# Rebalancing Scalar and Vector work: softmax row sums, the v2 PSUM evacuation and the place of the row max in the Vector step

A Trainium2 kernel in raw Bass, reviewed for correctness before it was run.

## The reference

~~~python
import numpy as np
import jax
import jax.numpy as jnp
def _softmax(x, axis=-1):
    return jax.nn.softmax(x, axis=axis)
def _gelu(x):
    return jax.nn.gelu(x, approximate=True)
def _silu(x):
    return jax.nn.silu(x)
def _sigmoid(x):
    return jax.nn.sigmoid(x)
def _layernorm(x, axis=-1, eps=1e-05):
    m = jnp.mean(x, axis=axis, keepdims=True)
    v = jnp.var(x, axis=axis, keepdims=True)
    return (x - m) / jnp.sqrt(v + eps)
def _scatter_add(tgt, idx, src, axis=0):
    return tgt.at[idx].add(src)
def _segment_sum(src, seg, n):
    return jax.ops.segment_sum(src, seg, n)
kernel_name = 'mk_xattn_seq_d1_seqx_r4_cb2151'
def setup_inputs(seed: int=0):
    np.random.seed(seed)
    _w = jnp.asarray
    def _rec_inputs():
        import jax
        import jax.numpy as jnp
        _rk = jax.random.key(seed)
        x = -0.0002928 + 1 * jax.random.normal(jax.random.fold_in(_rk, 1), (128, 128, 256), jnp.float32)
        _lenS = 128 - jax.random.randint(jax.random.fold_in(_rk, 7), (128,), 0, max(1, 128 // 4) + 1, jnp.int32)
        _lenS2 = 128 - jax.random.randint(jax.random.fold_in(_rk, 8), (128,), 0, max(1, 128 // 4) + 1, jnp.int32)
        _ctx_1024P = jax.random.normal(jax.random.fold_in(_rk, 11), (128, 16, 256), jnp.float32)
        _ctx_1024c = jax.random.dirichlet(jax.random.fold_in(_rk, 511), 0.3 * jnp.ones((16,), jnp.float32), (128, 128))
        _ctx_1024t = jnp.einsum('bsk,bkd->bsd', _ctx_1024c, _ctx_1024P)
        _ctx_1024t = _ctx_1024t * jax.lax.rsqrt(jnp.mean(jnp.square(_ctx_1024t)) + 1e-12) * 0.953939
        ctx_1024 = -0.00232552 + 0.998121 * (_ctx_1024t + 0.3 * jax.random.normal(jax.random.fold_in(_rk, 611), (128, 128, 256), jnp.float32))
        return (x, ctx_1024)
    x, ctx_1024 = _rec_inputs()
    def _L0_xattn_setup():
        import jax, jax.numpy as jnp
        import numpy as np
        B, N, M, D, H = (2, 512, 77, 256, 16)
        DH = D // H
        SCALE = DH ** (-0.5)
        EPS = 1e-05
        def _round_ste(x):
            return x + jax.lax.stop_gradient(jnp.round(x) - x)
        def _fq(x, delta, zp, n_bits):
            xi = _round_ste(x / delta) + zp
            xq = jnp.clip(xi, 0.0, 2.0 ** n_bits - 1.0)
            return (xq - zp) * delta
        def _ln(x, g, b):
            mu = jnp.mean(x, -1, keepdims=True)
            var = jnp.var(x, -1, keepdims=True)
            return (x - mu) * jax.lax.rsqrt(var + EPS) * g + b
        def _attn(x, ctx, wq, wk, wv, wo, bo, dq, dk, dv, dw):
            b, n, _ = x.shape
            m = ctx.shape[1]
            q = (x @ wq).reshape(b, n, H, DH).transpose(0, 2, 1, 3)
            k = (ctx @ wk).reshape(b, m, H, DH).transpose(0, 2, 1, 3)
            v = (ctx @ wv).reshape(b, m, H, DH).transpose(0, 2, 1, 3)
            sim = jnp.einsum('bhid,bhjd->bhij', _fq(q, dq, 128.0, 8), _fq(k, dk, 128.0, 8)) * SCALE
            attn = jax.nn.softmax(sim, axis=-1)
            out = jnp.einsum('bhij,bhjd->bhid', _fq(attn, dw, 0.0, 8), _fq(v, dv, 128.0, 8))
            out = out.transpose(0, 2, 1, 3).reshape(b, n, D)
            return out @ wo + bo
        key = jax.random.key(seed)
        ks = jax.random.split(key, 16)
        w = lambda k, s: jax.random.normal(k, s, jnp.float32) * 0.02
        d = lambda v: jnp.full((1,), v, jnp.float32)
        return {'x': jax.random.normal(ks[0], (B, N, D), jnp.float32), 'context': jax.random.normal(ks[1], (B, M, D), jnp.float32), 'ln1_g': jnp.ones((D,), jnp.float32), 'ln1_b': jnp.zeros((D,), jnp.float32), 'ln2_g': jnp.ones((D,), jnp.float32), 'ln2_b': jnp.zeros((D,), jnp.float32), 'ln3_g': jnp.ones((D,), jnp.float32), 'ln3_b': jnp.zeros((D,), jnp.float32), 'a1_wq': w(ks[2], (D, D)), 'a1_wk': w(ks[3], (D, D)), 'a1_wv': w(ks[4], (D, D)), 'a1_wo': w(ks[5], (D, D)), 'a1_bo': jnp.zeros((D,), jnp.float32), 'a2_wq': w(ks[6], (D, D)), 'a2_wk': w(ks[7], (D, D)), 'a2_wv': w(ks[8], (D, D)), 'a2_wo': w(ks[9], (D, D)), 'a2_bo': jnp.zeros((D,), jnp.float32), 'ff_w1': w(ks[10], (D, 8 * D)), 'ff_b1': jnp.zeros((8 * D,), jnp.float32), 'ff_w2': w(ks[11], (4 * D, D)), 'ff_b2': jnp.zeros((D,), jnp.float32), 'd_q1': d(0.02), 'd_k1': d(0.02), 'd_v1': d(0.02), 'd_w1': d(1.0 / 255.0), 'd_q2': d(0.02), 'd_k2': d(0.02), 'd_v2': d(0.02), 'd_w2': d(1.0 / 255.0)}
    _L0_xattn_all = _L0_xattn_setup()
    _L0_xattn_in = {k: v for k, v in _L0_xattn_all.items() if k in ('ln1_g', 'ln1_b', 'ln2_g', 'ln2_b', 'ln3_g', 'ln3_b', 'a1_wq', 'a1_wk', 'a1_wv', 'a1_wo', 'a1_bo', 'a2_wq', 'a2_wk', 'a2_wv', 'a2_wo', 'a2_bo', 'ff_w1', 'ff_b1', 'ff_w2', 'ff_b2', 'd_q1', 'd_k1', 'd_v1', 'd_w1', 'd_q2', 'd_k2', 'd_v2', 'd_w2')}
    del _L0_xattn_all
    return {'x': x, 'ctx_1024': ctx_1024, 'L0_xattn_ln1_g': _L0_xattn_in['ln1_g'], 'L0_xattn_ln1_b': _L0_xattn_in['ln1_b'], 'L0_xattn_ln2_g': _L0_xattn_in['ln2_g'], 'L0_xattn_ln2_b': _L0_xattn_in['ln2_b'], 'L0_xattn_ln3_g': _L0_xattn_in['ln3_g'], 'L0_xattn_ln3_b': _L0_xattn_in['ln3_b'], 'L0_xattn_a1_wq': _L0_xattn_in['a1_wq'], 'L0_xattn_a1_wk': _L0_xattn_in['a1_wk'], 'L0_xattn_a1_wv': _L0_xattn_in['a1_wv'], 'L0_xattn_a1_wo': _L0_xattn_in['a1_wo'], 'L0_xattn_a1_bo': _L0_xattn_in['a1_bo'], 'L0_xattn_a2_wq': _L0_xattn_in['a2_wq'], 'L0_xattn_a2_wk': _L0_xattn_in['a2_wk'], 'L0_xattn_a2_wv': _L0_xattn_in['a2_wv'], 'L0_xattn_a2_wo': _L0_xattn_in['a2_wo'], 'L0_xattn_a2_bo': _L0_xattn_in['a2_bo'], 'L0_xattn_ff_w1': _L0_xattn_in['ff_w1'], 'L0_xattn_ff_b1': _L0_xattn_in['ff_b1'], 'L0_xattn_ff_w2': _L0_xattn_in['ff_w2'], 'L0_xattn_ff_b2': _L0_xattn_in['ff_b2'], 'L0_xattn_d_q1': _L0_xattn_in['d_q1'], 'L0_xattn_d_k1': _L0_xattn_in['d_k1'], 'L0_xattn_d_v1': _L0_xattn_in['d_v1'], 'L0_xattn_d_w1': _L0_xattn_in['d_w1'], 'L0_xattn_d_q2': _L0_xattn_in['d_q2'], 'L0_xattn_d_k2': _L0_xattn_in['d_k2'], 'L0_xattn_d_v2': _L0_xattn_in['d_v2'], 'L0_xattn_d_w2': _L0_xattn_in['d_w2']}
def reference(x, ctx_1024, L0_xattn_ln1_g, L0_xattn_ln1_b, L0_xattn_ln2_g, L0_xattn_ln2_b, L0_xattn_ln3_g, L0_xattn_ln3_b, L0_xattn_a1_wq, L0_xattn_a1_wk, L0_xattn_a1_wv, L0_xattn_a1_wo, L0_xattn_a1_bo, L0_xattn_a2_wq, L0_xattn_a2_wk, L0_xattn_a2_wv, L0_xattn_a2_wo, L0_xattn_a2_bo, L0_xattn_ff_w1, L0_xattn_ff_b1, L0_xattn_ff_w2, L0_xattn_ff_b2, L0_xattn_d_q1, L0_xattn_d_k1, L0_xattn_d_v1, L0_xattn_d_w1, L0_xattn_d_q2, L0_xattn_d_k2, L0_xattn_d_v2, L0_xattn_d_w2):
    import jax
    import jax.numpy as jnp
    def _L0_xattn_ref(x, context, ln1_g, ln1_b, ln2_g, ln2_b, ln3_g, ln3_b, a1_wq, a1_wk, a1_wv, a1_wo, a1_bo, a2_wq, a2_wk, a2_wv, a2_wo, a2_bo, ff_w1, ff_b1, ff_w2, ff_b2, d_q1, d_k1, d_v1, d_w1, d_q2, d_k2, d_v2, d_w2):
        import jax, jax.numpy as jnp
        import numpy as np
        B, N, M, D, H = (2, 512, 77, 256, 16)
        DH = D // H
        SCALE = DH ** (-0.5)
        EPS = 1e-05
        def _round_ste(x):
            return x + jax.lax.stop_gradient(jnp.round(x) - x)
        def _fq(x, delta, zp, n_bits):
            xi = _round_ste(x / delta) + zp
            xq = jnp.clip(xi, 0.0, 2.0 ** n_bits - 1.0)
            return (xq - zp) * delta
        def _ln(x, g, b):
            mu = jnp.mean(x, -1, keepdims=True)
            var = jnp.var(x, -1, keepdims=True)
            return (x - mu) * jax.lax.rsqrt(var + EPS) * g + b
        def _attn(x, ctx, wq, wk, wv, wo, bo, dq, dk, dv, dw):
            b, n, _ = x.shape
            m = ctx.shape[1]
            q = (x @ wq).reshape(b, n, H, DH).transpose(0, 2, 1, 3)
            k = (ctx @ wk).reshape(b, m, H, DH).transpose(0, 2, 1, 3)
            v = (ctx @ wv).reshape(b, m, H, DH).transpose(0, 2, 1, 3)
            sim = jnp.einsum('bhid,bhjd->bhij', _fq(q, dq, 128.0, 8), _fq(k, dk, 128.0, 8)) * SCALE
            attn = jax.nn.softmax(sim, axis=-1)
            out = jnp.einsum('bhij,bhjd->bhid', _fq(attn, dw, 0.0, 8), _fq(v, dv, 128.0, 8))
            out = out.transpose(0, 2, 1, 3).reshape(b, n, D)
            return out @ wo + bo
        h1 = _ln(x, ln1_g, ln1_b)
        x = _attn(h1, h1, a1_wq, a1_wk, a1_wv, a1_wo, a1_bo, d_q1, d_k1, d_v1, d_w1) + x
        h2 = _ln(x, ln2_g, ln2_b)
        x = _attn(h2, context, a2_wq, a2_wk, a2_wv, a2_wo, a2_bo, d_q2, d_k2, d_v2, d_w2) + x
        h3 = _ln(x, ln3_g, ln3_b)
        hg = h3 @ ff_w1 + ff_b1
        a, g = jnp.split(hg, 2, axis=-1)
        x = a * jax.nn.gelu(g, approximate=False) @ ff_w2 + ff_b2 + x
        return x
    x = _L0_xattn_ref(x, ctx_1024, L0_xattn_ln1_g, L0_xattn_ln1_b, L0_xattn_ln2_g, L0_xattn_ln2_b, L0_xattn_ln3_g, L0_xattn_ln3_b, L0_xattn_a1_wq, L0_xattn_a1_wk, L0_xattn_a1_wv, L0_xattn_a1_wo, L0_xattn_a1_bo, L0_xattn_a2_wq, L0_xattn_a2_wk, L0_xattn_a2_wv, L0_xattn_a2_wo, L0_xattn_a2_bo, L0_xattn_ff_w1, L0_xattn_ff_b1, L0_xattn_ff_w2, L0_xattn_ff_b2, L0_xattn_d_q1, L0_xattn_d_k1, L0_xattn_d_v1, L0_xattn_d_w1, L0_xattn_d_q2, L0_xattn_d_k2, L0_xattn_d_v2, L0_xattn_d_w2)
    return x
_drawn_inputs = setup_inputs
def setup_inputs(seed=0):
    import zlib
    import numpy as np
    out = dict(_drawn_inputs(seed))
    spreads = {'L0_xattn_ln1_g': (1.0, 0.6),
     'L0_xattn_ln1_b': (0.0, 0.8),
     'L0_xattn_ln2_g': (1.0, 0.6),
     'L0_xattn_ln2_b': (0.0, 2.0),
     'L0_xattn_ln3_g': (1.0, 0.6),
     'L0_xattn_ln3_b': (0.0, 0.8),
     'L0_xattn_a1_bo': (0.0, 0.1),
     'L0_xattn_a2_bo': (0.0, 0.1),
     'L0_xattn_ff_b1': (0.0, 0.469),
     'L0_xattn_ff_b2': (0.0, 0.1)}
    factors = {'L0_xattn_a1_wq': 8.0,
     'L0_xattn_a1_wk': 8.0,
     'L0_xattn_a1_wv': 4.178,
     'L0_xattn_a1_wo': 4.123,
     'L0_xattn_a2_wq': 8.0,
     'L0_xattn_a2_wk': 8.0}
    for name, (base, spread) in spreads.items():
        noise = np.random.default_rng([zlib.crc32(name.encode()), seed]).standard_normal(out[name].shape)
        drawn = base * np.exp(spread * noise) if base else spread * noise
        out[name] = jnp.asarray(drawn.astype(out[name].dtype))
    for name, factor in factors.items():
        out[name] = (out[name] * factor).astype(out[name].dtype)
    return out
~~~

## The kernel before

This version passed the check below.

Parts that the change does not touch are left out, as marked.

~~~python
from contextlib import ExitStack
import concourse.bass as bass
from concourse import mybir
F32, F32R, BF16, F16 = mybir.dt.float32, mybir.dt.float32r, mybir.dt.bfloat16, mybir.dt.float16
I8, U8, U16, I32 = mybir.dt.int8, mybir.dt.uint8, mybir.dt.uint16, mybir.dt.int32
ALU = mybir.AluOpType
ACT = mybir.ActivationFunctionType
AX = mybir.AxisListType
P = 128
NB, D, H = 128, 256, 16
DH = D // H
C = D // P
GS = 4
TOK = GS * P
NG = NB // GS
FF = 4 * D
FB = FF // P
EPS = 1e-5
SCALE = DH ** -0.5
FP16_1024 = 0x6400
STEPS = 16
LOOP = 10
ACT_SUMS = (1, 1, 2, 1, 1, 1, 0, 1, 0, 1, 0, 1, 0, 1, 1, 1)
JOBS = [
    [("ctxT", 0), ("ctxT", 1), ("down", 2), ("wo2", 2)],
    [("k2", 0), ("down", 3)],
    [("k2", 1), ("wo2", 3), ("v2", 0)],
    [("v2", 1)],
    [("ln2T", 0), ("ln2T", 1), ("wo1", 0)],
    [("ln3T", 0), ("ln3T", 1), ("q2", 0), ("q2", 1)],
    [("gate", 0), ("gate", 1)],
    [("wo1", 1), ("up", 0), ("up", 1), ("ln1T", 0), ("ln1T", 1)],
    [("q1", 0), ("gate", 2), ("gate", 3)],
    [("wo1", 2), ("up", 2), ("up", 3)],
    [("q1", 1), ("gate", 4), ("gate", 5)],
    [("wo1", 3), ("up", 4), ("up", 5)],
    [("k1", 0), ("gate", 6), ("gate", 7)],
    [("up", 6), ("up", 7), ("k1", 1)],
    [("v1", 0), ("down", 0), ("wo2", 0)],
    [("v1", 1), ("down", 1), ("wo2", 1)],
]
FIRST_FULL = 3
def group_of(kind, arg):
    if kind in ("ln1T", "q1", "k1", "v1"):
        return 1
    if kind == "wo1":
        return 0
    if kind in ("ctxT", "k2", "v2", "ln2T", "q2"):
        return -1
    if kind == "wo2":
        return -1 if arg < 2 else -2
    if kind == "down":
        return -2 if arg < 2 else -3
    return -2
class Iteration:
    def __init__(self, i, like):
        self.i, self.like = i, like
        self.jobs = {}
        for step in JOBS:
            for kind, arg in step:
                if 0 <= like + group_of(kind, arg) < NG:
                    self.jobs[kind, arg] = len(self.jobs)
    def has(self, offset):
        return 0 <= self.like + offset < NG
    def step_jobs(self, t):
        return [j for j in JOBS[t] if j in self.jobs]
    def jobs_before(self):
# ... lines 68 to 71 left out
        full = len(Iteration(FIRST_FULL, FIRST_FULL).jobs)
        if self.like < NG - 1:
            return (self.i - FIRST_FULL) * full + before
        return (NG - 1 - FIRST_FULL) * full + before + sum(len(Iteration(k, k).jobs) for k in range(NG - 1, self.like))
    def job(self, kind, arg):
        return self.jobs_before() + self.jobs[kind, arg]
    def bank(self, kind, arg):
        return self.jobs[kind, arg] % 2
    def has_duo(self, t):
        return self.has(0) if t < STEPS // 2 else self.has(-1)
    def duo(self, t):
        if self.like == 0:
            return t
        if self.like == NG:
            return STEPS * (NG - 1) + t
        return self.i * STEPS + (t - STEPS // 2)
    def earlier(self):
        return Iteration(self.i - 1, self.like - 1)
    def ahead(self, t):
        return (self, t) if t < STEPS else (Iteration(self.i + 1, self.like + 1), t - STEPS)
    def back(self, t):
        return (self, t) if t >= 0 else (self.earlier(), t + STEPS)
def build(nc, a, out):
    ctx = ExitStack()
    with ctx:
        def sb(name, shape, dt):
            return ctx.enter_context(nc.sbuf_tensor(name, shape, dt))
        def sem(name):
            return ctx.enter_context(nc.semaphore(name))
        def split(name, shape):
            return sb(name + "_hi", shape, F32R), sb(name + "_lo", shape, F32R)
        W = {k: split(k, [P, C, D]) for k in ("q1", "k1", "v1", "wo1", "q2", "k2", "v2", "wo2")}
# ... lines 104 to 151 left out
        S = ctx.enter_context(nc.psum_tensor("S", [P, 4, 512], F32))
        pT = ctx.enter_context(nc.psum_tensor("pT", [P, 1024], BF16))
        O = ctx.enter_context(nc.psum_tensor("O", [P, 512], F32))
        L = [ctx.enter_context(nc.psum_tensor(f"L{b}", [P, 512], F32)) for b in range(2)]
        par_in = sem("par_in"); w_in = sem("w_in"); const_done = sem("const_done"); const_pool = sem("const_pool")
        par_done = sem("par_done"); w_raw_used = sem("w_raw_used"); w_step = sem("w_step")
        x_in = sem("x_in"); ctx_in = sem("ctx_in"); xr_in = sem("xr_in"); out_done = sem("out_done")
        job_done = sem("job_done")
        emptied = [sem(f"emptied{b}") for b in range(2)]
        scores_done = sem("scores_done"); turned = sem("turned"); pv_done = sem("pv_done")
        max_done = sem("max_done"); shift_done = sem("shift_done"); exp_done = sem("exp_done")
# ... lines 163 to 170 left out
        qk_cast = [sem(f"qk_cast{s}") for s in (1, 2)]
        v_cast = [sem(f"v_cast{s}") for s in (1, 2)]
        xb1_done = sem("xb1_done"); xb2_done = sem("xb2_done")
        xb3_done = sem("xb3_done")
# ... lines 175 to 179 left out
        def of_group(view, g):
            if isinstance(g, int):
                return view[g]
            return view[bass.ds(g, 1)].rearrange("o s b d -> (o s) b d")
        def wait(eng, s, value):
            if not isinstance(value, int) or value > 0:
                eng.wait_ge(s, value)
        def run(eng, body):
            for i in range(-1, FIRST_FULL):
                body(Iteration(i, i))
            with eng.Fori(FIRST_FULL, NG - 1) as i:
                body(Iteration(i, LOOP))
            for i in range(NG - 1, NG + 3):
                body(Iteration(i, i))
        def half_before(it):
            if it.like == LOOP:
                return (it.i - FIRST_FULL) * (len(it.jobs) // 2) + Iteration(FIRST_FULL, FIRST_FULL).jobs_before() // 2
            return it.jobs_before() // 2
        def wait_emptied(eng, it, kind, arg):
            eng.wait_ge(emptied[it.bank(kind, arg)], half_before(it) + it.jobs[kind, arg] // 2 + 1)
        def wait_bank(eng, it, kind, arg):
            wait(eng, emptied[it.bank(kind, arg)], half_before(it) + it.jobs[kind, arg] // 2)
        def wait_all_before(eng, it):
            for b in range(2):
                wait(eng, emptied[b], half_before(it))
        def wait_x2(eng, it):
            wait_emptied(eng, it, "wo2", 3)
            if it.bank("wo2", 2) != it.bank("wo2", 3):
                wait_emptied(eng, it, "wo2", 2)
        def unit(it, t):
            if it.like == 0:
                return t // 2
            if it.like == NG:
                return (STEPS * (NG - 1) + t) // 2
            return it.i * (STEPS // 2) + (t - STEPS // 2) // 2
        def wo_unit(it, kind, s):
            if kind == "wo1":
                return it, 2 * s
            return (it, 8 + 2 * s) if s < 2 else (it.earlier(), 8 + 2 * s)
        def cast_order(kind, arg):
            return {"q1": 0, "k1": 2, "k2": 0, "q2": 2}[kind] + arg
        block = ctx.enter_context(nc.Block())
        stage = ex[:, :, :].rearrange("p r n -> p (r n)")
        w_dram = {
            "q1": "a1_wq", "k1": "a1_wk", "v1": "a1_wv", "wo1": "a1_wo",
            "q2": "a2_wq", "k2": "a2_wk", "v2": "a2_wv", "wo2": "a2_wo",
        }
        PIECES = [["q1", "k1", "v1", "wo1"], ["q2", "k2", "v2", "wo2"], ["w1", 0], ["w1", 1], ["w2"]]
        @block.sync
        def _(sp):
            sp.sem_inc(out_done, 16)
            with nc.allow_non_contiguous_dma(reason="small parameters, once"):
                for s in range(3):
                    sp.dma_start(ln_g[:, s, :], a[f"ln{s + 1}_g"].rearrange("(c p) -> p c", p=P)).then_inc(par_in, 16)
                    sp.dma_start(ln_b[:, s, :], a[f"ln{s + 1}_b"].rearrange("(c p) -> p c", p=P)).then_inc(par_in, 16)
                for n, k in enumerate(("q1", "k1", "v1", "w1", "q2", "k2", "v2", "w2")):
                    sp.dma_start(delta[:, n:n + 1], a[f"d_{k}"].rearrange("(o n) -> o n", o=1).to_broadcast([P, 1])).then_inc(par_in, 16)
                for n, k in enumerate(("a1_bo", "a2_bo", "ff_b2")):
                    sp.dma_start(bias_row[:, n, :], a[k].rearrange("(o n) -> o n", o=1).to_broadcast([P, D])).then_inc(par_in, 16)
                sp.dma_start(ff_bias[:, :], a["ff_b1"].rearrange("(m p) -> p m", p=P)).then_inc(par_in, 16)
            for n, piece in enumerate(PIECES):
                wait(sp, w_step, n)
                if piece[0] == "w1":
                    sp.dma_start(stage, a["ff_w1"][piece[1] * P:(piece[1] + 1) * P, :]).then_inc(w_in, 64)
                elif piece[0] == "w2":
                    sp.dma_start(stage.rearrange("p (f n) -> p f n", f=FB),
                                 a["ff_w2"].rearrange("(f p) n -> p f n", p=P)).then_inc(w_in, 64)
                else:
                    for j, k in enumerate(piece):
                        sp.dma_start(stage[:, j * C * D:(j + 1) * C * D].rearrange("p (c n) -> p c n", c=C),
# ... lines 250 to 256 left out
            def body(it):
                i = it.i
                if it.has(1):
                    wait(sp, job_done, it.job("ctxT", 1) + 1 if it.has(-1) else it.jobs_before())
                    sp.sem_inc(sp_waited, 1)
                    sp.dma_start(xin[:, :, :], of_group(x_v, i + 1)).then_inc(x_in, 16)
                if it.has(-3):
                    store(it, i - 3, 1)
                if it.has(0):
                    wait(sp, job_done, it.job("ln1T", 1) + 1 if it.has(1) else it.job("ctxT", 1) + 1)
                    sp.sem_inc(sp_waited, 1)
                    sp.dma_start(xin[:, :, :], of_group(ctx_v, i)).then_inc(ctx_in, 16)
                if it.has(1):
                    if it.has(0):
                        wait_emptied(sp, it, "wo1", 3)
                        sp.sem_inc(sp_waited, 1)
                        wait_emptied(sp, it, "wo1", 2)
                    sp.sem_inc(sp_waited, 1)
                    sp.dma_start(xr[:, :, :], of_group(x_v, i + 1)).then_inc(xr_in, 16)
                if it.has(-2):
                    store(it, i - 2, 0)
            run(sp, body)
            sp.wait_ge(out_done, NG * 2 * 16 + 16)
        @block.tensor
        def _(pe):
# ... lines 282 to 308 left out
            pe.wait_ge(w_step, len(PIECES))
            def transposes(it, kind, c, src):
                for s in range(GS):
                    last = pe.transpose(L[it.bank(kind, c)][:, s * P:(s + 1) * P], src[:, s, c * P:(c + 1) * P], ident_f[:, :])
                last.then_inc(job_done, 1)
            def three_passes(dst, w, h, blocks, start_free=True):
                n = 0
# ... lines 316 to 320 left out
            def feature_job(it, kind, arg, w, m, h):
                three_passes(L[it.bank(kind, arg)][:, :], lambda x, c: W[w][x][:, c, m * P:(m + 1) * P],
                             lambda y, c: h[y][:, c, :], C).then_inc(job_done, 1)
            def token_job(it, kind, arg, w, h, blocks):
                for s in range(2):
                    tok = slice((2 * arg + s) * P, (2 * arg + s + 1) * P)
                    last = three_passes(L[it.bank(kind, arg)][:, s * D:(s + 1) * D], lambda x, c: h[x][:, c, tok],
                                        lambda y, c: W[w][y][:, c, :], blocks)
                last.then_inc(job_done, 1)
            hq, hf, yy = (hq_hi, hq_lo), (hf_hi, hf_lo), (y_hi, y_lo)
            def wait_transposed(it, kind, arg, source):
                for c in range(C):
                    if it.bank(source, c) != it.bank(kind, arg):
                        wait_emptied(pe, it, source, c)
            def job(it, kind, arg):
                i = it.i
                wait_bank(pe, it, kind, arg)
# ... lines 338 to 352 left out
                elif kind in ("v1", "v2"):
                    wait_transposed(it, kind, arg, {"v1": "ln1T", "v2": "ctxT"}[kind])
                    token_job(it, kind, arg, kind, hq, C)
                elif kind in ("gate", "up"):
                    wait_transposed(it, kind, arg, "ln3T")
                    feature_job(it, kind, arg, "w1", arg + (FB if kind == "gate" else 0), hf)
                elif kind == "down":
# ... lines 360 to 363 left out
                    three_passes(L[it.bank(kind, arg)][:, 0:D], lambda x, c: yy[x][:, c, tok],
                                 lambda y, c: W["w2"][y][:, c, :], FB).then_inc(job_done, 1)
                else:
                    src, step = wo_unit(it, kind, arg)
                    pe.wait_ge(o_lo_done, unit(src, step) + 1)
                    r = (step // 2) % 2
                    three_passes(L[it.bank(kind, arg)][:, 0:D], lambda x, c: (o_hi, o_lo)[x][:, r, c, :],
                                 lambda y, c: W[kind][y][:, c, :], C).then_inc(job_done, 1)
            def scores(it, t):
                n, att, s, hf_ = it.duo(t), t // 8, t // 2 % GS, t % 2
                wait(pe, exp_done, (n - 1) * 2)
                pe.wait_ge(qk_cast[att], (it.i - att + 1) * 4)
                for q in range(2):
# ... lines 377 to 383 left out
            def turn(it, t):
                n, r = it.duo(t), t % 2
                pe.wait_ge(norm_done, n + 1)
                wait(pe, pt_done, n)
                pair = pn[:, r, :].bitcast(BF16)
                for m in range(4):
                    last = pe.transpose(pT[:, m * P:(m + 1) * P], pair[:, m * P:(m + 1) * P], ident_b[:, :])
                last.then_inc(turned, 1)
            def pv(it, t):
                n, att, s, hf_, r = it.duo(t), t // 8, t // 2 % GS, t % 2, t % 2
                if hf_ == 0:
                    wait(pe, o_lo_done, unit(it, t))
                    pe.wait_ge(v_cast[att], (it.i - att + 1) * 2)
                    for c in range(C):
                        for par in range(2):
# ... lines 399 to 411 left out
            def body(it):
                for t in range(STEPS):
                    f, ft = it.ahead(t + 1)
                    if t % 2 == 0 and f.has_duo(ft):
                        scores(f, ft)
                    b, bt = it.back(t - 2)
                    jobs = it.step_jobs(t)
                    head = 0 if t % 2 == 0 and jobs and jobs[0][0][:2] == "wo" else 1
                    for j in jobs[:head]:
                        job(it, *j)
                    if b.has_duo(bt):
                        turn(b, bt)
                    for j in jobs[head:2]:
                        job(it, *j)
                    f, ft = it.ahead(t + 2)
                    if t % 2 == 0 and f.has_duo(ft):
                        scores(f, ft)
                    for j in jobs[2:]:
                        job(it, *j)
                    if b.has_duo(bt):
                        pv(b, bt)
            run(pe, body)
        @block.scalar
        def _(act):
            scale_reg = [act.alloc_register(f"score_scale{s}") for s in (1, 2)]
            act.wait_ge(par_done, 1)
            for s in range(2):
                act.reg_load(scale_reg[s], score_scale[0:1, s:s + 1].bitcast(I32))
            def exps(it, t, q):
                n, r, att = it.duo(t), t % 2, t // 8
                if q == 0:
                    act.wait_ge(shift_done, n + 1)
                    wait(act, norm_done, n - 1)
                for h in range(4 * q, 4 * q + 4):
                    kw = {"accum_out": total[:, r, h:h + 1]} if q >= 2 - ACT_SUMS[t] else {}
                    last = act.activation(ex[:, r, h * P:(h + 1) * P], S[:, 2 * r + q, (h % 4) * P:(h % 4 + 1) * P],
                                          ACT.Exp, bias=shift[:, r, h:h + 1], scale=scale_reg[att], **kw)
                last.then_inc(exp_done, 1)
            def o_out(it, t):
                act.wait_ge(pv_done, it.duo(t) + 1)
                act.activation(o_hi[:, t // 2 % 2, :, :].rearrange("p c n -> p (c n)"), O[:, 0:C * P],
                               ACT.Copy).then_inc(o_hi_done, 1)
            def job(it, kind, arg):
                i, bank = it.i, it.bank(kind, arg)
                if kind in ("ctxT", "ln1T", "ln2T", "ln3T"):
                    act.wait_ge(job_done, it.job(kind, arg) + 1)
                    dst = hf_hi if kind == "ln3T" else hq_hi
                    act.activation(dst[:, arg, :], L[bank][:, :], ACT.Copy).then_inc(hi_done[kind], 1)
                elif kind in ("q1", "k1", "q2", "k2"):
                    st = int(kind[1]) - 1
                    g = i + group_of(kind, arg)
                    k = cast_order(kind, arg)
                    act.wait_ge(job_done, it.job(kind, arg) + 1)
                    wait(act, qk_cast[st], g * 4 + k - 1)
                    col = {"q1": 0, "k1": 1, "q2": 2}.get(kind)
                    bias = 0.0 if col is None else qk_bias[:, col, arg:arg + 1]
                    act.activation(q8[:, st, k % 2, :], L[bank][:, :], ACT.Identity, bias=bias).then_inc(emptied[bank], 1)
                elif kind == "gate":
                    act.wait_ge(job_done, it.job(kind, arg) + 1)
                    wait(act, y_lo_done, (i - 2) * FB + arg - 3)
                    act.activation(gelu[:, arg % 4, :], L[bank][:, :], ACT.Gelu,
                                   bias=ff_bias[:, FB + arg:FB + arg + 1]).then_inc(emptied[bank], 1)
            def ln_norm(st, x, g):
                act.wait_ge(rstd_done[st], g + 1)
                for s in range(GS):
                    last = act.activation(x[:, s, :], x[:, s, :], ACT.Identity, scale=rstd[:, st, s:s + 1],
                                          bias=offset[:, st, s:s + 1])
                last.then_inc(norm_x[st], 1)
            def layer_norms(it, t):
                i = it.i
                if t == 3 and it.has(-1):
                    act.wait_ge(xb2_done, i)
                    ln_norm(1, xa, i - 1)
                if t == 3 and it.has(1):
                    ln_norm(0, xin, i + 1)
                if t == 4 and it.has(-2):
                    act.wait_ge(xb3_done, i - 1)
                    ln_norm(2, x2, i - 2)
            def body(it):
                for t in range(STEPS):
                    jobs = it.step_jobs(t)
                    early = 2 if jobs and jobs[0][0].endswith("T") else 0
                    for q in range(2):
                        if it.has_duo(t):
                            exps(it, t, q)
                        if q == 0:
                            for j in jobs[:early]:
                                job(it, *j)
                    b, bt = it.back(t - 3)
                    if bt % 2 and b.has_duo(bt):
                        o_out(b, bt)
                    for j in jobs[early:]:
                        job(it, *j)
                    layer_norms(it, t)
            run(act, body)
        @block.vector
        def _(dve):
# ... lines 509 to 535 left out
            dve.tensor_copy(ident_b[:, :], ident_f[:, :]).then_inc(par_done, 1)
            def split_weight(name, src, sel, scale):
                hi, lo = W[name]
                for c, col in scale:
# ... lines 540 to 545 left out
            for n, piece in enumerate(PIECES):
# ... lines 547 to 565 left out
                else:
                    for j, k in enumerate(piece):
                        src = stage[:, j * C * D:(j + 1) * C * D].rearrange("p (c n) -> p c n", c=C)
                        if k[0] == "w":
                            cols = [(c, out_scale[:, n:n + 1]) for c in range(C)]
                        else:
                            rs = ("q1", "k1", "v1", "q2", "k2", "v2").index(k)
                            cols = [(c, row_scale[:, rs, c:c + 1]) for c in range(C)]
                        last = split_weight(k, src, lambda x: x[:, :, :], cols)
                last.then_inc(w_step, 1)
                dve.wait_ge(w_step, n + 1)
            def heads(ap):
                return ap.rearrange("p (h k) -> p h k", k=P)
            def row_max(it, t):
                n, r = it.duo(t), t % 2
                dve.wait_ge(scores_done, n + 1)
                wait(dve, exp_done, (n - 1) * 2)
                dve.tensor_reduce(negmax[:, r, :], heads(S[:, 2 * r:2 * r + 2, :].rearrange("p a n -> p (a n)")), AX.X, ALU.max,
                                  negate=True).then_inc(max_done, 1)
# ... lines 585 to 587 left out
            def total_count(it, t):
                made = [k for k in range(STEPS) if ACT_SUMS[k] < 2]
                done = len([k for k in made if k <= t])
                half = len([k for k in made if k < STEPS // 2])
                if it.like == 0:
                    return done
                return it.i * len(made) - (len(made) - half) + done - (half if it.like == NG else 0)
            def row_sum(it, t):
                n, r = it.duo(t), t % 2
                dve.wait_ge(exp_done, (n + 1) * 2)
                m = 8 - 4 * ACT_SUMS[t]
                if m:
                    dve.tensor_reduce(total[:, r, 0:m], heads(ex[:, r, 0:m * P]), AX.X, ALU.add).then_inc(total_done, 1)
                    dve.wait_ge(total_done, total_count(it, t))
                wait(dve, norm_done, n - 1)
                dve.reciprocal(inv_total[:, r, :], total[:, r, :]).then_inc(inv_done, 1)
            def unpack(it, t):
                n, r = it.duo(t), t % 2
                dve.wait_ge(turned, n + 1)
                wait(dve, pv_done, n - 1)
                pairs = pT[:, 0:512].bitcast(U16)
                dve.tensor_scalar(pt[:, r, 0:512], pairs, 255, FP16_1024, ALU.bitwise_and, ALU.bitwise_or)
# ... lines 610 to 612 left out
                r = t // 2 % 2
                dve.wait_ge(o_hi_done, unit(it, t) + 1)
                flat = lambda x: x[:, r, :, :].rearrange("p c n -> p (c n)")
                dve.tensor_tensor(flat(o_lo), O[:, 0:C * P], flat(o_hi).bitcast(F32), ALU.subtract).then_inc(o_lo_done, 1)
            def cast(it, kind, arg):
                st = int(kind[1]) - 1
                k = cast_order(kind, arg)
                wait_emptied(dve, it, kind, arg)
                last_scores(it, st)
                src = q8[:, st, k % 2, :]
                if kind[0] == "q":
                    dve.tensor_copy(qb[st][:, arg, :], src).then_inc(qk_cast[st], 1)
                else:
                    dve.tensor_scalar(km[st][:, arg, 0, :], src, half_parity[:, 0:1], None, ALU.mult)
                    dve.tensor_scalar(km[st][:, arg, 1, :], src, half_parity[:, 1:2], None,
                                      ALU.mult).then_inc(qk_cast[st], 1)
            def job(it, kind, arg):
                i, bank = it.i, it.bank(kind, arg)
                g = i + group_of(kind, arg)
                if kind in ("ctxT", "ln1T", "ln2T", "ln3T"):
                    dve.wait_ge(job_done, it.job(kind, arg) + 1)
                    dve.wait_ge(hi_done[kind], g * C + arg + 1)
                    hi, lo = (hf_hi, hf_lo) if kind == "ln3T" else (hq_hi, hq_lo)
                    dve.tensor_tensor(lo[:, arg, :], L[bank][:, :], hi[:, arg, :].bitcast(F32),
                                      ALU.subtract).then_inc(emptied[bank], 1)
                elif kind in ("v1", "v2"):
                    st = int(kind[1]) - 1
                    dve.wait_ge(job_done, it.job(kind, arg) + 1)
                    wait(dve, v_cast[0], v_casts(it, st, arg, 0))
                    wait(dve, v_cast[1], v_casts(it, st, arg, 1))
                    src = L[bank][:, :].rearrange("p (s n) -> p s n", s=2)
                    if st == 0:
                        dve.tensor_tensor(v8[:, :, :], src, v1_bias[:, :].unsqueeze(1).to_broadcast([P, 2, D]),
                                          ALU.add).then_inc(emptied[bank], 1)
                    else:
                        dve.tensor_copy(v8[:, :, :], src).then_inc(emptied[bank], 1)
                    wait_emptied(dve, it, kind, arg)
                    last_products(it, st)
                    for par in range(2):
                        v_in = v8[:, :, :].rearrange("p s (a h d) -> p s a h d", h=2, d=DH)[:, :, :, par, :]
                        v_out = vp[st][:, 2 * arg:2 * arg + 2, par, :, par * DH:(par + 1) * DH]
                        last = dve.tensor_copy(v_out, v_in)
                    last.then_inc(v_cast[st], 1)
                elif kind == "wo1":
                    dve.wait_ge(job_done, it.job(kind, arg) + 1)
                    dve.wait_ge(xb1_done, g + 1)
                    dve.tensor_tensor(xa[:, arg, :], L[bank][:, 0:D], xr[:, arg, :], ALU.add).then_inc(emptied[bank], 1)
                elif kind == "wo2":
                    dve.wait_ge(job_done, it.job(kind, arg) + 1)
                    dve.wait_ge(xb2_done, g + 1)
                    dve.tensor_tensor(x2[:, arg, :], L[bank][:, 0:D], xb2[:, arg, :], ALU.add).then_inc(emptied[bank], 1)
                elif kind == "up":
                    dve.wait_ge(job_done, it.job(kind, arg) + 1)
                    wait_emptied(dve, it, "gate", arg)
                    y = gelu[:, arg % 4, :]
                    dve.scalar_tensor_tensor(out=y, in0=L[bank][:, :], scalar=ff_bias[:, arg:arg + 1], in1=y, op0=ALU.add,
                                             op1=ALU.mult).then_inc(emptied[bank], 1)
                    wait_emptied(dve, it, kind, arg)
                    dve.tensor_copy(y_hi[:, arg, :], y).then_inc(y_hi_done, 1)
                elif kind == "down":
                    dve.wait_ge(job_done, it.job(kind, arg) + 1)
                    dve.wait_ge(xb3_done, g + 1)
                    dve.tensor_tensor(xb3[:, arg, :], L[bank][:, 0:D], xb3[:, arg, :], ALU.add).then_inc(emptied[bank], 1)
            def v_casts(it, st, arg, other):
                if other == st:
                    return (it.i + (1 if st == 0 else -1)) * 2 + arg
                if st == 0:
                    return it.i * 2 if it.has(-1) else 0
                return (it.i + 1) * 2 if it.has(0) else NG * 2
            def last_scores(it, st):
                if st == 0 and it.has(0):
                    dve.wait_ge(scores_done, it.duo(7) + 1)
                if st == 1 and it.earlier().has(-1):
                    dve.wait_ge(scores_done, it.earlier().duo(15) + 1)
            def last_products(it, st):
                if st == 0 and it.has(0):
                    dve.wait_ge(pv_done, it.duo(7) + 1)
                if st == 1 and it.earlier().has(-1):
                    dve.wait_ge(pv_done, it.earlier().duo(15) + 1)
            def ln_stats(it, st, x, g):
                for s in range(GS):
                    last = dve.bn_stats(bn[:, st, s, :], x[:, s, :])
                last.then_inc(bn_done[st], 1)
                dve.wait_ge(bn_done[st], g + 1)
                dve.sem_inc(dve_waited, 1)
                for s in range(GS):
                    last = dve.bn_aggr(mv[:, st, s, :], bn[:, st, s, :])
                last.then_inc(mv_done[st], 1)
            def late(it, t, kind, arg):
                jobs = it.step_jobs(t)
                n = len(jobs)
                while n > 0 and jobs[n - 1][0] in ("wo1", "wo2", "down") and jobs[n - 1] != ("wo2", 3):
                    n -= 1
                return (kind, arg) in jobs[n:]
            def layer_norms(it, t):
                i = it.i
                if t == 0 and it.has(-1):
                    wait_all_before(dve, it)
                    ln_stats(it, 1, xa, i - 1)
                if t == 2 and it.has(-2):
                    wait_x2(dve, it)
                    ln_stats(it, 2, x2, i - 2)
                if t == 1 and it.has(1):
                    dve.wait_ge(x_in, (i + 2) * 16)
                    ln_stats(it, 0, xin, i + 1)
            def body(it):
                for t in range(STEPS):
                    b1, t1 = it.back(t - 1)
                    b2, t2 = it.back(t - 2)
                    if b1.has_duo(t1):
                        row_sum(b1, t1)
                    for j in b1.step_jobs(t1):
                        if late(b1, t1, *j):
                            job(b1, *j)
                    f, ft = it.ahead(t + 1)
                    if f.has_duo(ft):
                        row_max(f, ft)
                    jobs = [j for j in it.step_jobs(t) if not late(it, t, *j)]
                    b3, t3 = it.back(t - 3)
                    turns = 2 if jobs and jobs[0][0].endswith("T") else 0
                    if t % 2 and jobs and jobs[0][0] == "wo1":
                        turns = 1
                    for j in jobs[:turns]:
                        job(it, *j)
                    if b2.has_duo(t2):
                        unpack(b2, t2)
                    if t3 % 2 and b3.has_duo(t3):
                        o_out(b3, t3)
                    for kind, arg in b1.step_jobs(t1):
                        if kind in ("q1", "k1", "q2", "k2"):
                            cast(b1, kind, arg)
                    for j in jobs[turns:]:
                        job(it, *j)
                    layer_norms(it, t)
            run(dve, body)
        @block.gpsimd
        def _(pool):
            pool.memset(ident_f[:, :], 0.0).then_inc(const_pool, 1)
            pool.wait_ge(const_pool, 1)
            pool.affine_select(out=ident_f[:, :], in_=ident_f[:, :], compare_op=ALU.not_equal, fill=1.0, base=0,
                               pattern=[[-1, P]], channel_multiplier=1).then_inc(const_pool, 1)
            pool.wait_ge(par_done, 1)
            def normalise(it, t):
                n, r, att = it.duo(t), t % 2, t // 8
                pool.wait_ge(inv_done, n + 1)
                wait(pool, turned, n - 1)
                pool.sem_inc(pool_waited, 1)
                view = pn[:, r, :].rearrange("p (m k h) -> p m h k", m=4, h=2)
# ... lines 761 to 765 left out
            def ln_rstd(it, st, g):
                pool.wait_ge(mv_done[st], g + 1)
                wait(pool, norm_x[st], g)
                pool.sem_inc(pool_waited, 1)
                pool.tensor_scalar(neg_mean[:, st, :], mv[:, st, :, 0], -1.0, None, ALU.mult)
# ... lines 771 to 774 left out
                pool.tensor_tensor(offset[:, st, :], neg_mean[:, st, :], rstd[:, st, :], ALU.mult).then_inc(rstd_done[st], 1)
            def with_bias(dst, src, n):
                return pool.tensor_tensor(dst[:, :, :], src[:, :, :], bias_row[:, n, :].unsqueeze(1).to_broadcast([P, GS, D]),
                                          ALU.add)
            def body(it):
                i = it.i
                for t in range(STEPS):
                    b1, t1 = it.back(t - 1)
                    if t == 0 and it.has(0):
                        pool.wait_ge(xr_in, (i + 1) * 16)
                        with_bias(xr, xr, 0).then_inc(xb1_done, 1)
                    if b1.has_duo(t1):
                        normalise(b1, t1)
                    if t == 1 and it.has(-1):
                        ln_rstd(it, 1, i - 1)
                    if t == 2 and it.has(1):
                        ln_rstd(it, 0, i + 1)
                    if t == 2 and it.has(-1):
                        if it.has(-2):
                            wait_x2(pool, it)
                        else:
                            wait_all_before(pool, it)
                        with_bias(xb2, xa, 1).then_inc(xb2_done, 1)
# ... lines 798 to 809 left out
_INS = ["x", "ctx_1024", "ln1_g", "ln1_b", "ln2_g", "ln2_b", "ln3_g", "ln3_b", "a1_wq", "a1_wk", "a1_wv", "a1_wo", "a1_bo",
        "a2_wq", "a2_wk", "a2_wv", "a2_wo", "a2_bo", "ff_w1", "ff_b1", "ff_w2", "ff_b2",
        "d_q1", "d_k1", "d_v1", "d_w1", "d_q2", "d_k2", "d_v2", "d_w2"]
def kernel(**inputs):
# ... lines 814 to 818 left out
    for name in _INS:
# ... lines 820 to 822 left out
        aps[name] = nc.dram_tensor("in_" + name, arr.shape, mybir.dt.from_np(arr.dtype), kind="ExternalInput").ap()
    out = nc.dram_tensor("out", (NB, P, D), F32, kind="ExternalOutput").ap()
# ... lines 825 to 827 left out
~~~

## The change

The change takes load off the Vector engine. Steps 0, 3 and 4 now get all eight softmax row sums from the Scalar engine's `accum_out`, and the Scalar engine also moves the v2 projection from PSUM into `v8`, leaving the Vector engine only the parity-split copies into `vp`. The `v_casts` counts move to a shared scope behind `wait_v8`, so both engines guard `v8` with the same numbers. On odd steps the row max runs before the previous step's late residual adds, so the exponentials can start earlier.

~~~diff
--- before.py
+++ after.py
@@ -19,9 +19,9 @@
 SCALE = DH ** -0.5
 FP16_1024 = 0x6400
 STEPS = 16
 LOOP = 10
-ACT_SUMS = (1, 1, 2, 1, 1, 1, 0, 1, 0, 1, 0, 1, 0, 1, 1, 1)
+ACT_SUMS = (2, 1, 2, 2, 2, 1, 0, 1, 0, 1, 0, 1, 0, 1, 1, 1)
 JOBS = [
     [("ctxT", 0), ("ctxT", 1), ("down", 2), ("wo2", 2)],
     [("k2", 0), ("down", 3)],
     [("k2", 1), ("wo2", 3), ("v2", 0)],
@@ -217,8 +217,17 @@
                 return it, 2 * s
             return (it, 8 + 2 * s) if s < 2 else (it.earlier(), 8 + 2 * s)
         def cast_order(kind, arg):
             return {"q1": 0, "k1": 2, "k2": 0, "q2": 2}[kind] + arg
+        def v_casts(it, st, arg, other):
+            if other == st:
+                return (it.i + (1 if st == 0 else -1)) * 2 + arg
+            if st == 0:
+                return it.i * 2 if it.has(-1) else 0
+            return (it.i + 1) * 2 if it.has(0) else NG * 2
+        def wait_v8(eng, it, kind, arg):
+            for other in range(2):
+                wait(eng, v_cast[other], v_casts(it, int(kind[1]) - 1, arg, other))
         block = ctx.enter_context(nc.Block())
         stage = ex[:, :, :].rearrange("p r n -> p (r n)")
         w_dram = {
             "q1": "a1_wq", "k1": "a1_wk", "v1": "a1_wv", "wo1": "a1_wo",
@@ -465,8 +474,13 @@
                     wait(act, qk_cast[st], g * 4 + k - 1)
                     col = {"q1": 0, "k1": 1, "q2": 2}.get(kind)
                     bias = 0.0 if col is None else qk_bias[:, col, arg:arg + 1]
                     act.activation(q8[:, st, k % 2, :], L[bank][:, :], ACT.Identity, bias=bias).then_inc(emptied[bank], 1)
+                elif kind == "v2":
+                    act.wait_ge(job_done, it.job(kind, arg) + 1)
+                    wait_v8(act, it, kind, arg)
+                    act.activation(v8[:, :, :].rearrange("p s n -> p (s n)"), L[bank][:, :],
+                                   ACT.Copy).then_inc(emptied[bank], 1)
                 elif kind == "gate":
                     act.wait_ge(job_done, it.job(kind, arg) + 1)
                     wait(act, y_lo_done, (i - 2) * FB + arg - 3)
                     act.activation(gelu[:, arg % 4, :], L[bank][:, :], ACT.Gelu,
@@ -636,17 +650,14 @@
                     dve.tensor_tensor(lo[:, arg, :], L[bank][:, :], hi[:, arg, :].bitcast(F32),
                                       ALU.subtract).then_inc(emptied[bank], 1)
                 elif kind in ("v1", "v2"):
                     st = int(kind[1]) - 1
-                    dve.wait_ge(job_done, it.job(kind, arg) + 1)
-                    wait(dve, v_cast[0], v_casts(it, st, arg, 0))
-                    wait(dve, v_cast[1], v_casts(it, st, arg, 1))
-                    src = L[bank][:, :].rearrange("p (s n) -> p s n", s=2)
                     if st == 0:
+                        dve.wait_ge(job_done, it.job(kind, arg) + 1)
+                        wait_v8(dve, it, kind, arg)
+                        src = L[bank][:, :].rearrange("p (s n) -> p s n", s=2)
                         dve.tensor_tensor(v8[:, :, :], src, v1_bias[:, :].unsqueeze(1).to_broadcast([P, 2, D]),
                                           ALU.add).then_inc(emptied[bank], 1)
-                    else:
-                        dve.tensor_copy(v8[:, :, :], src).then_inc(emptied[bank], 1)
                     wait_emptied(dve, it, kind, arg)
                     last_products(it, st)
                     for par in range(2):
                         v_in = v8[:, :, :].rearrange("p s (a h d) -> p s a h d", h=2, d=DH)[:, :, :, par, :]
@@ -672,14 +683,8 @@
                 elif kind == "down":
                     dve.wait_ge(job_done, it.job(kind, arg) + 1)
                     dve.wait_ge(xb3_done, g + 1)
                     dve.tensor_tensor(xb3[:, arg, :], L[bank][:, 0:D], xb3[:, arg, :], ALU.add).then_inc(emptied[bank], 1)
-            def v_casts(it, st, arg, other):
-                if other == st:
-                    return (it.i + (1 if st == 0 else -1)) * 2 + arg
-                if st == 0:
-                    return it.i * 2 if it.has(-1) else 0
-                return (it.i + 1) * 2 if it.has(0) else NG * 2
             def last_scores(it, st):
                 if st == 0 and it.has(0):
                     dve.wait_ge(scores_done, it.duo(7) + 1)
                 if st == 1 and it.earlier().has(-1):
@@ -720,13 +725,15 @@
                     b1, t1 = it.back(t - 1)
                     b2, t2 = it.back(t - 2)
                     if b1.has_duo(t1):
                         row_sum(b1, t1)
+                    f, ft = it.ahead(t + 1)
+                    if t % 2 and f.has_duo(ft):
+                        row_max(f, ft)
                     for j in b1.step_jobs(t1):
                         if late(b1, t1, *j):
                             job(b1, *j)
-                    f, ft = it.ahead(t + 1)
-                    if f.has_duo(ft):
+                    if t % 2 == 0 and f.has_duo(ft):
                         row_max(f, ft)
                     jobs = [j for j in it.step_jobs(t) if not late(it, t, *j)]
                     b3, t3 = it.back(t - 3)
                     turns = 2 if jobs and jobs[0][0].endswith("T") else 0
~~~

## The check

The check is the build for the chip, then a run in the instruction-level simulator with its race detector on. The run must end, and the outputs must be finite and agree with the reference within bounds. The ways it can end:

A. it passes
B. a data race: two accesses to the same memory (SBUF, PSUM or DRAM) that nothing orders, a PSUM bank conflict among them
C. a semaphore race: a wait that different increments can meet, or an increment or clear that is not ordered with a wait and can change what the wait sees
D. deadlock or hang: instructions wait on each other for ever, whether the build finds the cycle, the simulator stops, or the run times out
E. NaN or inf turns up in an output or on the way
F. wrong values: finite, but they differ from the reference by more than the check allows
G. a read of memory that was never written or still holds another tile's data, or an access out of bounds
H. the build refuses the kernel: no space, an operand or instruction that the hardware rules do not allow, or a check of the builder such as low-precision accumulation
I. the chip stops the program with an error

## The review, before the run

**`v8`, now written by two engines.**
- ACT writes it for v2, DVE writes it for v1, and DVE reads it for both.
- Read after write: ACT's Copy does `.then_inc(emptied[bank], 1)`, and DVE still runs `wait_emptied(dve, it, kind, arg)` before the `v_in` copies.
- Write after read: ACT calls `wait_v8`. For v2 in iteration i it asks `v_cast[1] >= (i-1)*2 + arg` and `v_cast[0] >= (i+1)*2`. By then v1 has been cast for groups 0..i, which is (i+1)*2.
- At i = 1 the values are 0 or 1, and 4. At i = NG, `has(0)` is false and the value is `NG*2`. All are exact.
- v1 keeps its own waits: `(i+1)*2 + arg` and `i*2`.

**`emptied[b]`.**
- The increment for v2 moves from DVE to ACT, still one per job.
- In a full iteration of 48 jobs, v2_0 is index 8 (bank 0, after k2_1) and v2_1 is index 9 (bank 1, after wo2_3).
- PE runs `wait_bank` before each job, and ACT waits on `job_done` before emptying. Increments on one bank therefore stay in job order whichever engine makes them.
- DVE drops its own `job_done` wait for v2. ACT's wait, followed by `emptied`, carries the same order.
- `ln2T` no longer learns of DVE progress directly from the v2 increment on this bank. PE's reads of `vp`, `qb` and `km` have their own `v_cast` and `qk_cast` waits; `xa` is guarded by the layer-norm chain.

**L bank access.** The Trainium skill's "PSUM — Partial Sum Buffer" page says two engines must not touch one bank and quadrant together. For v2 only PE and ACT touch L, ordered by `job_done` and `emptied`.

**Deadlock through v2.**
- ACT step 2 needs PE's v2_0. That follows wo2_3, which needs DVE `o_out` of (earlier, 15), which needs ACT's `o_out`. ACT issues that before its jobs.
- PE's `scores` for step 4 also precedes v2_0 and needs `exps` of step 2, already issued by ACT.
- ACT step 3 waits for DVE's v2_0 cast in DVE step 2. Every DVE wait up to there is met by ACT at step 2 or earlier.
- DVE step 3 then waits for ACT step 3, whose `exps` needs the row max of step 3, done in DVE step 2. No cycle.
- Iteration 1 (no wo2_3) and iteration NG (no duos below step 8) were also walked.

**Row max moved on odd steps.**
- Only steps 1, 5 and 15 have late jobs from the even step before: down_2 and wo2_2, wo1_0, down_0 and wo2_0.
- PE issues `scores(ahead(t + 2))` after at most `jobs[:2]` of the even step. Those two jobs use different banks, so neither needs the other emptied. Their bank predecessors come from earlier steps and are emptied before DVE reaches the odd step.
- For step 15, `scores` of the next step 0 also needs the k1_1 cast, made in DVE step 14.
- In iteration 0, wo1_0 precedes `scores(6)` on PE but needs only the `o_out` of DVE step 4.
- The row max shares no buffer with the residual adds.

**`total` and `total_done`.**
- With `ACT_SUMS` 2, `m` is 0, so there is no reduce, increment or wait.
- `made` has 12 entries, 4 in the first half. Iteration 0 makes 4. Iteration 1 at step 1 waits for 12 - 8 + 1 = 5. Iteration NG's formula also closes.
- ACT overwrites `total[:, r, 0:4]` only after `norm_done >= n-1`, hence after the reciprocal of duo n-2. DVE reads it after `exp_done >= (n+1)*2`. Step 2 already ran this way.

**Shapes and numerics.** `v8` flattened is [P, 512], matching L. The v2 values are about 16 quantisation steps in spread, far from saturation. ACT already produces `q8` from L with Identity.

**Least trust.** The Copy into `v8`: its rounding must match the Vector copy it replaces. The declaration of `v8` is not visible, and `q8` is the only precedent. After that comes the ACT–DVE handshake of steps 2 and 3.

Chances: A 0.91, B 0.02, C 0.015, D 0.025, E 0.003, F 0.015, G 0.002, H 0.008, I 0.002.

Forecast: A

## The result

The version passed the check.

## Which parts matter

Each of these was run through the same check:

- the change without its part at lines 469 to 469 (from `elif kind == "gate":`) of the kernel before: deadlocked ("DeadlockException: Deadlock detected! / simulate(): machine quiescent with 23 timeline(s) still parked — deadlock: /   core 0 I-105: parked on SemWait { wait: SyncWait { sync_type: semaphore, id: 111, ant_name: Some("job_done"), wait_mode: sem_ge_imm, wait_value: Some(34), wait_reg: None }, receive_overhead_ns: 0 }")
- the change without its part at lines 640 to 648 (from `dve.wait_ge(job_done, it.job(kind, arg) + 1)`) of the kernel before: failed with a data race ("PsumBankConflict: PSUM bank conflict (core 0): DVE READ(L0) and the earlier Activation READ(L0) both use PSUM bank 6, partitions 0-31, and nothing orders them: the earlier instruction is Activation instruction #117 and engine DVE is only synchronized with Activation instructions through #107. Two engines may not access one 2048-byte PSUM bank within the same 32-partition quadrant at the same time, reads included and whether or not their bytes overlap (here partitions 0-127 on Activation and 0-127 on DVE): the bank is one single-ported RAM per partition a")

## Why

**Ownership of the v2 evacuation.** The pass rests mainly on one engine, and only one, emptying the bank after each v2 job. The two reduced runs show the failure on each side of that.

- **Nobody empties it.** The run without ACT's `elif kind == "v2":` branch deadlocked. In iteration 1, `JOBS` leaves v2_0 at index 4 and ln2T_0 at index 6, both on bank 0, after 8 + 12 = 20 earlier jobs.
  - DVE, in step 2, runs `wait_emptied(dve, it, kind, arg)` for v2_0 and asks for 10 + 2 + 1 = 13 on `emptied[0]`.
  - PE issues v2_0 in step 2 and v2_1 in step 3. At the end of step 3 it runs `pv` for step 1, whose `pt` comes from an `unpack` that DVE would reach only in its step 3 (the wait itself is in lines left out). The next job on bank 0, ln2T_0 in step 4, would ask `wait_bank` for 10 + 3 = 13 as well.
  - k2_0 made the 12th increment and the missing Copy was to make the 13th, so DVE stays parked, and PE behind it.
  - The reported wait, `job_done` at 34, equals job ln1T_1 of that iteration (20 + 13 + 1). That fits SP's wait before it loads the context; SP is a bystander further down the chain.
- **Both empty it.** The run that kept DVE's old waits and `tensor_copy` failed with a PSUM bank conflict on L0, bank 6. Both engines waited only for `job_done` and the same `v_cast` counts, and nothing ordered one against the other. The tool names two reads as the conflict, which matches the rule on the Trainium skill's "PSUM — Partial Sum Buffer" page. `emptied` would also have counted twice per v2 job; that run did not get so far.

In the passing version ACT reads L after `job_done`. DVE reads `v8`, not L, after `emptied`. PE reuses the bank after the same count.

**`v8`.** Write after read is held by `wait_v8(act, it, kind, arg)`. For v2_0 of iteration 1 it asks `v_cast[1] >= 0` and `v_cast[0] >= 4`, which is all v1 casts of groups 0 and 1. For v2_1 it asks `v_cast[1] >= 1`, the end of DVE's reads for v2_0. Without this line ACT could overwrite `v8` under DVE's parity copies (not run).

**`emptied` with a new producer.** PE starts a job on a bank only after the previous job there was emptied. Increments by ACT and DVE on one semaphore therefore keep job order, and `wait_x2` still means what it meant before.

**Row sums.** With `ACT_SUMS[t]` at 2, `m` is 0, so `row_sum` makes no `total_done` increment. `total_count` derives its numbers from the same tuple: 12 counted steps, 4 in the first half. Iteration 1, step 1 waits for 12 - 8 + 1 = 5, after 4 from iteration 0. A count written as a literal would have been left waiting for too many (not run). ACT's writes to `total` follow `wait(act, norm_done, n - 1)`, and DVE's read follows `exp_done`.

**Row max on odd steps.** DVE now waits for the next even step's scores before the late adds. PE issues those scores after at most `jobs[:2]` of the even step. At steps 0 and 4 of a full iteration, these are two transposes. At step 14 they are v1_0 and down_0, on different banks. No score therefore waits for an add that DVE is holding back.

**Not settled.** The row-sum change, the row-max move and `wait_v8` were not removed one at a time. The declaration of `v8` and several waits lie in lines left out.

## On a chip

A simulator pass leaves open whether the Scalar engine's `ACT.Copy` from PSUM into `v8` rounds on a chip as the Vector `tensor_copy` it replaces did. Nothing shown settles that; the nearest precedent in the printed code is `q8`, which ACT already writes from L with `ACT.Identity`. Whether the move saves time is not shown either.

## The review in hindsight

The review was right. The deciding step was the pair of claims that `emptied` still gets "one per job" and that for v2 "only PE and ACT touch L, ordered by `job_done` and `emptied`". The two reduced runs break exactly these: with no emptier the kernel deadlocked, and with two emptiers it hit a bank conflict on L0.

Its counts for `v_cast` and `total_done` hold when worked again from the printed code, including iteration 1 at step 1 with 5. Its walk through steps 1, 5 and 15 also covers every odd step that follows an even step with late adds.

It put least trust in the rounding of the Copy into `v8`. The passing outputs close that for the simulator only. The sentence that the moved row max "shares no buffer with the residual adds" is true and bears on data hazards; for deadlock, what matters is the PE order of `scores` against `jobs[:2]`, which it also gave.

## What to carry to other kernels

When the emptying of a PSUM bank moves from one engine to another, check that the release semaphore is raised exactly once for each job and that any two engines which read the bank are ordered: with no release, this kernel deadlocked, and with two unordered readers, it had a bank conflict even though both accesses were reads. Remove the old owner's access together with its increment, and give the new owner the wait for the bank's data and the waits that protected the destination buffer. In a deadlock report, count the awaited value back to a job, since the engine named may be only a bystander.
